# A change to a kernel

A Trainium2 kernel in raw Bass. Each change is traced through the code before it is run; then its result is given, and at the end why.

## The inputs

The reference program's inputs, by name, type and shape:

~~~text
L0_attn_x: float32 [4, 2048, 512]
L0_attn_mu_r: float32 [512]
L0_attn_mu_k: float32 [512]
L0_attn_mu_v: float32 [512]
L0_attn_wkv_w: float32 [512]
L0_attn_wkv_u: float32 [512]
L0_attn_Wr: float32 [512, 512]
L0_attn_Wk: float32 [512, 512]
L0_attn_Wv: float32 [512, 512]
L0_attn_Wo: float32 [512, 512]
L0_ffn_W1: float32 [2048, 512]
L0_ffn_W2: float32 [512, 2048]
L0_ffn_W3: float32 [2048, 512]
~~~

## The kernel

This version passes the check below. Parts that the changes do not touch are left out, as marked.

~~~python
from contextlib import ExitStack
import concourse.bass as bass
import numpy as np
from concourse import mybir
B, T, C, H = 4, 2048, 512, 2048
P = 128
N = 512
CHUNKS = B * T // N
CHUNKS_PER_ROW = T // N
KT = C // P
TT = N // P
FT = H // P
EPS = 1e-5
START = -1e38
LAG = 2
RING = 4
RAW = 4
MIX_AHEAD = 3
HID_SLOTS = 3
FLIP_AT = 12
def unit_order():
    order = [(q, kt) for q in ("k", "v", "r") for kt in range(KT)]
    for j in range(FT):
        order += [("w1", j), ("w3", j)]
        if j >= LAG:
            order.append(("w2", j - LAG))
        c, behind = divmod(j - 5, 4)
        if behind == 0 and c >= 0:
            order.append(("wo", c))
    return order + [("w2", FT - 2), ("wo", KT - 1), ("w2", FT - 1)]
UNITS = unit_order()
UNIT_AT = {u: n for n, u in enumerate(UNITS)}
NU = len(UNITS)
PLAIN = [u for u in UNITS if u[0] != "w2"]
PLAIN_AT = {u: m for m, u in enumerate(PLAIN)}
RESIDENT = PLAIN[1::4]
RESIDENT_AT = {u: n for n, u in enumerate(RESIDENT)}
EARLY = 5
STREAMED = [u for u in UNITS if u not in RESIDENT_AT]
STREAMED_AT = {u: n for n, u in enumerate(STREAMED)}
TURNS = len(STREAMED) // RING
assert len(STREAMED) % RING == 0
POOL_COLUMNS, DVE_COLUMNS = slice(0, 224), slice(224, C)
def split_in_step(j):
    return [m for m, u in enumerate(PLAIN) if m >= 14 and (
        u[1] == j + 1 if u[0] != "wo" else (4 * u[1] + 5 if u[1] < KT - 1 else FT) == j + 1)]
def w2_split_in_step(j):
    return range(FT * j // 3, FT * (j + 1) // 3) if j < 3 else ()
def of_slot(units, slot):
    return [u for u in units if u in STREAMED_AT and STREAMED_AT[u] % RING == slot]
def build(nc, x, w_units, vectors, hadamard, identity, out):
    f32, f32r = mybir.dt.float32, mybir.dt.float32r
    ALU, ACT = mybir.AluOpType, mybir.ActivationFunctionType
    split = nc.dram_tensor("split_units", [NU, P, 2 * C], f32, kind="Internal").ap()
# ... lines 55 to 57 left out
    with ctx:
        def sb(name, shape, dt=f32, stack=ctx):
            return stack.enter_context(nc.sbuf_tensor(name, shape, dt))
        def sem(name):
            return ctx.enter_context(nc.semaphore(name))
        ident = sb("ident", [P, P])
        had = sb("had", [P, P])
        vec = sb("vec", [P, 5, KT])
# ... lines 66 to 78 left out
        banks = [ctx.enter_context(nc.psum_tensor(f"bank{i}", [P, N], f32)) for i in range(4)]
        acc = [ctx.enter_context(nc.psum_tensor(f"acc{i}", [P, C], f32)) for i in range(TT)]
        xn = sb("xn", [P, TT, C])
        xt = sb("xt", [P, KT, N + 1])
        xs = sb("xs", [P, 2, KT, N], f32r)
        mixf = [sb(f"mixf{i}", [P, N]) for i in range(MIX_AHEAD)]
        mix = [sb(f"mix{i}", [P, 2, N], f32r) for i in range(MIX_AHEAD)]
        kvr = sb("kvr", [P, 3, KT, N])
        hidf = [sb(f"hidf{i}", [P, N]) for i in range(HID_SLOTS)]
        hid = [sb(f"hid{i}", [P, 2, N], f32r) for i in range(HID_SLOTS)]
        raw = [sb(f"raw{i}", [P, C]) for i in range(RAW)]
        ring = [sb(f"ring{i}", [P, 2, C], f32r) for i in range(RING)]
        resident = [sb(f"resident{i}", [P, 2, C], f32r) for i in range(EARLY)]
        with ExitStack() as early:
            fly = [sb(f"fly{i}", [P, FT, C], f32, early) for i in range(2)]
        att = [sb(f"att{i}", [P, 2, N], f32r) for i in range(2)]
        tmp = [sb(f"tmp{i}", [P, N]) for i in range(7)]
        pab = sb("pab", [P, 3, N + 1])
        res = sb("res", [P, TT, C])
        resident += [sb(f"resident{i}", [P, 2, C], f32r) for i in range(EARLY, len(RESIDENT))]
        per = {}
        def counted(name, n):
            s = sem(name)
            per[s.name] = n
            return s
        const_loaded = sem("const_loaded")
        const_made = sem("const_made")
        decay_made = sem("decay_made")
        w2_loaded = [sem(f"w2_loaded{i}") for i in range(4)]
        raw_loaded = [sem(f"raw_loaded{i}") for i in range(RAW)]
        w2_stored = [sem(f"w2_stored{i}") for i in range(2)]
        unit_stored = [sem(f"unit_stored{i}") for i in range(RING)]
        x_loaded = counted("x_loaded", 16)
        res_loaded = counted("res_loaded", 16)
        out_stored = counted("out_stored", 16)
        slot_loaded = [counted(f"slot_loaded{i}", 16 * TURNS) for i in range(RING)]
        w2_psum = sem("w2_psum")
        w2_copied = sem("w2_copied")
        fly_dve = sem("fly_dve")
        fly_pool = sem("fly_pool")
        w2_hi, w2_lo = sem("w2_hi"), sem("w2_lo")
        unit_hi, unit_lo = sem("unit_hi"), sem("unit_lo")
        unit_done = counted("unit_done", NU)
        rkv_bank = counted("rkv_bank", 9)
        xt_psum = counted("xt_psum", KT)
# ... lines 124 to 147 left out
        def wait(eng, s, t, k):
            value = t * per[s.name] + k
            if not isinstance(value, int) or value > 0:
                eng.wait_ge(s, value)
        def wait_unit(eng, t, unit):
            wait(eng, unit_done, t, UNIT_AT[unit] + 1)
        def wait_item(eng, t, n):
            wait(eng, unit_done, t, n + 1 if n >= 0 else n + 13 - NU)
        block = ctx.enter_context(nc.Block())
        def over_chunks(eng, chunk):
            chunk(0)
            with eng.Fori(1, CHUNKS - 1) as t:
                chunk(t)
            chunk(CHUNKS - 1)
        def is_last(t):
            return isinstance(t, int) and t == CHUNKS - 1
        @block.sync
        def _(sp):
            def rows(a, t):
                return a[bass.ds(t * N, N), :].rearrange("(t p) c -> p t c", p=P)
            def load_x(t):
                wait(sp, xt_psum, t - 1, KT)
                sp.dma_start(xn[:, :, :], rows(x, t)).then_inc(x_loaded, 16)
            def load_residual(t):
                if isinstance(t, int) and t == 0:
                    sp.wait_ge(w2_lo, FT)
                wait(sp, out_stored, t - 1, 16)
                sp.dma_start(res[:, :, :], rows(x, t)).then_inc(res_loaded, 16)
            def store(t):
                wait(sp, out_ready, t, TT)
                sp.dma_start(rows(out, t), res[:, :, :]).then_inc(out_stored, 16)
            def load_unit(t, unit):
                n = STREAMED_AT[unit]
                wait(sp, unit_done, t, UNIT_AT[STREAMED[n - RING]] + 1 - (NU if n < RING else 0))
                sp.dma_start(ring[n % RING][:, :, :].bitcast(f32),
                             split[UNIT_AT[unit]].rearrange("p (a c) -> p a c", a=2))\
                    .then_inc(slot_loaded[n % RING], 16)
            def load_raw(m):
                if m >= RAW:
                    sp.wait_ge(unit_lo, m + 1 - RAW)
                name, i = PLAIN[m]
                sp.dma_start(raw[m % RAW][:, :], w_units[name][i]).then_inc(raw_loaded[m % RAW], 16)
            def store_w2(j):
                sp.wait_ge(w2_lo, j + 1)
                sp.dma_start(split[UNIT_AT["w2", j]].rearrange("p (a c) -> p a c", a=2),
                             att[j % 2][:, :, :].bitcast(f32)).then_inc(w2_stored[j % 2], 16)
            def first_chunk():
                for n, unit in enumerate(UNITS):
                    if unit[0] == "w1":
                        for j in w2_split_in_step(unit[1]):
                            store_w2(j)
                    if unit[0] == "w2":
                        i, j = STREAMED_AT[unit], unit[1]
                        sp.wait_ge(w2_stored[j % 2], 16 * (j // 2 + 1))
                        stored = of_slot([u for u in PLAIN if UNIT_AT[u] < n], i % RING)
                        sp.wait_ge(unit_stored[i % RING], 16 * len(stored))
                        load_unit(0, unit)
                        continue
                    m = PLAIN_AT[unit]
                    sp.wait_ge(unit_lo, m + 1)
                    if unit in STREAMED_AT:
                        sp.dma_start(split[n].rearrange("p (a c) -> p a c", a=2),
                                     ring[STREAMED_AT[unit] % RING][:, :, :].bitcast(f32))\
                            .then_inc(unit_stored[STREAMED_AT[unit] % RING], 16)
                    if m + RAW < len(PLAIN):
                        load_raw(m + RAW)
                    if unit == ("w1", 1):
                        load_x(1)
                    if unit == ("w1", 6):
                        load_residual(0)
            def chunk(t):
                for n, unit in enumerate(STREAMED):
                    load_unit(t, unit)
                    if n == 4 and not is_last(t):
                        load_x(t + 1)
                    if n == 9:
                        store(t - 1)
                    if n == 20:
                        load_residual(t)
            sp.dma_start(xn[:, :, :], rows(x, 0)).then_inc(x_loaded, 16)
            sp.dma_start(ident[:, :], identity).then_inc(const_loaded, 16)
            sp.dma_start(vec[:, :, :], vectors).then_inc(const_loaded, 16)
            for m in range(RAW):
                load_raw(m)
            sp.dma_start(had[:, :], hadamard).then_inc(const_loaded, 16)
            for i in range(4):
                sp.dma_start(fly[0][:, 4 * i:4 * i + 4, :],
                             w_units["w2"][4 * i:4 * i + 4].rearrange("j p c -> p j c")).then_inc(w2_loaded[i], 16)
            first_chunk()
            for i in range(RING):
                sp.wait_ge(unit_stored[i], 16 * len(of_slot(PLAIN, i)))
            with sp.Fori(1, CHUNKS - 1) as t:
                chunk(t)
            chunk(CHUNKS - 1)
            store(CHUNKS - 1)
            wait(sp, out_stored, CHUNKS - 1, 16)
        def butterflies(eng, done, half_stage, cols):
            stage, difference = divmod(half_stage, 2)
            h = 2 ** stage
            view = "p (g two h) c -> p g two h c"
            src, dst = (fly[(stage + i) % 2][:, :, :].rearrange(view, two=2, h=h) for i in (1, 0))
            if not stage:
                eng.wait_ge(w2_copied, FT)
            elif not difference:
                eng.wait_ge(done, 2 * stage)
            for g in range(FT // (2 * h)):
                last = eng.tensor_tensor(dst[:, g, difference, :, cols], src[:, g, 0, :, cols],
                                         src[:, g, 1, :, cols], ALU.subtract if difference else ALU.add)
            last.then_inc(done, 1)
        @block.gpsimd
        def _(pool):
            def inverse_root(t):
                wait(pool, var_ready, t, 1)
                pool.tensor_tensor(rstd[:, :], var_eps[:, :], half[:, :], ALU.pow).then_inc(rstd_ready, 1)
            pool.wait_ge(const_made, 1)
            inverse_root(0)
            for i in range(8):
                butterflies(pool, fly_pool, i, POOL_COLUMNS)
            inverse_root(1)
            with pool.Fori(2, CHUNKS) as t:
                inverse_root(t)
        @block.tensor
        def _(pe):
            def weights(t, unit):
                first = isinstance(t, int) and t == 0
                if first and unit in PLAIN_AT:
                    pe.wait_ge(unit_lo, PLAIN_AT[unit] + 1)
                if unit in RESIDENT_AT:
                    return resident[RESIDENT_AT[unit]]
                n = STREAMED_AT[unit]
                w2 = of_slot([("w2", j) for j in range(FT)], n % RING)
                if first and unit in w2:
                    pe.wait_ge(slot_loaded[n % RING], 16 * (w2.index(unit) + 1))
                elif not first:
                    wait(pe, slot_loaded[n % RING], t, 16 * (n // RING + 1 + len(w2) - TURNS))
                return ring[n % RING]
            def transposes(t, kts, into):
                wait(pe, xn_ready, t, TT)
                for kt in kts:
                    for tt in range(TT):
                        last = pe.transpose(banks[into + kt % 2][:, tt * P:(tt + 1) * P],
                                            xn[:, tt, kt * P:(kt + 1) * P], ident[:, :])
                    last.then_inc(xt_psum, 1)
# ... lines 291 to 345 left out
            def ffn_down(t, j):
                wait(pe, hid_hi, t, j + 1)
                wait(pe, hid_lo, t, j + 1)
                down(t, ("w2", j), hid[j % HID_SLOTS], first=j == 0, final=j == FT - 1)
            def att_down(t, c):
                wait(pe, att_hi, t, c + 1)
                wait(pe, att_lo, t, c + 1)
                down(t, ("wo", c), att[c % 2])
            def chunk(t):
                for n in range(12):
                    rkv_item(t, n)
                for j in range(FT):
                    up(t, j)
                    if j in (FLIP_AT, FLIP_AT + 1) and not is_last(t):
                        wait(pe, hid_full, t, j)
                        transposes(t + 1, (0, 1) if j == FLIP_AT else (2, 3), 2 - 2 * (j % 2))
                    if j >= LAG:
                        ffn_down(t, j - LAG)
                    if j >= 5 and j % 4 == 1:
                        att_down(t, (j - 5) // 4)
                ffn_down(t, FT - 2)
                att_down(t, KT - 1)
                ffn_down(t, FT - 1)
            pe.wait_ge(const_loaded, 48)
            transposes(0, (0, 1), 2)
            transposes(0, (2, 3), 0)
            for j in range(FT):
                pe.wait_ge(w2_loaded[j // 4], 16)
                if j >= TT:
                    pe.wait_ge(w2_copied, j + 1 - TT)
                pe.matmul(acc[j % TT][:, :], had[:, :], fly[0][:, j, :], start=True, stop=True).then_inc(w2_psum, 1)
            over_chunks(pe, chunk)
        @block.scalar
        def _(act):
            def mix_first(t, n):
                q, kt = divmod(n, KT)
                if n == 0:
                    wait(act, xt_copied, t, KT)
                    wait(act, shift_ready, t, 1)
                wait(act, mix_lo, t, n + 1 - MIX_AHEAD)
                act.activation(mixf[n % MIX_AHEAD][:, :], xt[:, kt, 0:N], ACT.Copy,
                               scale=one_less_mu[:, q, kt:kt + 1]).then_inc(mix_prev, 1)
            def mix_second(t, n):
                wait(act, mix_full, t, n + 1)
                wait_item(act, t, n - MIX_AHEAD)
                act.activation(mix[n % MIX_AHEAD][:, 0, :], mixf[n % MIX_AHEAD][:, :],
                               ACT.Copy).then_inc(mix_hi, 1)
            def evacuate(t, q):
                for m in range(KT):
                    if m < KT - 1:
                        wait(act, rkv_bank, t, 3 * q + m + 1)
                    else:
                        wait_item(act, t, 4 * q + 3)
                    if q == 0 and m == 0:
                        wait(act, att_full, t - 1, KT)
                    act.activation(kvr[:, q, m, :], banks[m][:, :], ACT.Tanh if q == 2 else ACT.Copy,
                                   scale=0.5 if q == 2 else 1.0).then_inc(kvr_ready, 1)
            def copy_xt(t, kts, bank):
                wait(act, shift_ready, t, 1)
                for kt in kts:
                    wait(act, xt_psum, t, kt + 1)
                    act.activation(xt[:, kt, 1:N + 1], banks[bank + kt % 2][:, :],
                                   ACT.Copy).then_inc(xt_copied, 1)
            def split_hi(m):
                unit = PLAIN[m]
                act.wait_ge(raw_loaded[m % RAW], 16 * (m // RAW + 1))
                if unit in RESIDENT_AT:
                    dst = resident[RESIDENT_AT[unit]]
                    if RESIDENT_AT[unit] == EARLY:
                        act.wait_ge(w2_lo, FT)
                else:
                    n = STREAMED_AT[unit]
                    dst = ring[n % RING]
                    if n >= RING:
                        act.wait_ge(unit_done, UNIT_AT[STREAMED[n - RING]] + 1)
                        stored = of_slot([u for u in PLAIN[:m]], n % RING)
                        act.wait_ge(unit_stored[n % RING], 16 * len(stored))
                act.activation(dst[:, 0, :], raw[m % RAW][:, :], ACT.Copy,
                               scale=0.5 if unit[0] == "wo" else 1.0).then_inc(unit_hi, 1)
            def split_w2_hi(j):
                if j == 0:
                    act.wait_ge(fly_dve, 8)
                    act.wait_ge(fly_pool, 8)
                if j >= 2:
                    act.wait_ge(w2_stored[j % 2], 16 * (j // 2))
                act.activation(att[j % 2][:, 0, :], fly[1][:, j, :], ACT.Copy).then_inc(w2_hi, 1)
            def exponentials(t, c):
                for i, a in enumerate((0, 1, 4, 5)):
                    wait(act, exp_arg, t, 4 * c + i + 1)
                    act.activation(tmp[a][:, :], tmp[a][:, :], ACT.Exp).then_inc(wkv_exp, 1)
            def chunk(t):
                first = isinstance(t, int) and t == 0
                wait(act, unit_done, t, UNIT_AT[("w3", FT - 1)] + 1 - NU)
                for kt in range(KT):
                    act.activation(xs[:, 0, kt, :], xt[:, kt, 1:N + 1], ACT.Copy).then_inc(xs_hi, 1)
                mix_first(t, MIX_AHEAD)
                for n in range(12):
                    if n % KT == KT - 1:
                        evacuate(t, n // KT)
                    if n + MIX_AHEAD < 12:
                        mix_second(t, n + MIX_AHEAD)
                    if n + MIX_AHEAD + 1 < 12:
                        mix_first(t, n + MIX_AHEAD + 1)
                    if first and n + RAW < 14:
                        split_hi(n + RAW)
                exponentials(t, 0)
                for j in range(FT):
                    f = hidf[j % HID_SLOTS]
                    wait_unit(act, t, ("w1", j))
                    wait(act, hid_lo, t, j + 1 - HID_SLOTS)
                    act.activation(f[:, :], banks[2 * (j % 2)][:, :], ACT.Tanh, scale=0.5)\
                        .then_inc(gate_tanh, 1)
                    if j in (FLIP_AT, FLIP_AT + 1) and not is_last(t):
                        copy_xt(t + 1, (0, 1) if j == FLIP_AT else (2, 3), 2 - 2 * (j % 2))
                    wait(act, hid_full, t, j + 1)
                    wait(act, unit_done, t, UNIT_AT[("w2", (j - HID_SLOTS) % FT)] + 1
                         - (NU if j < HID_SLOTS else 0))
                    act.activation(hid[j % HID_SLOTS][:, 0, :], f[:, :], ACT.Copy).then_inc(hid_hi, 1)
                    if first:
                        for m in split_in_step(j):
                            split_hi(m)
                        for i in w2_split_in_step(j):
                            split_w2_hi(i)
                    c, stage = divmod(j + 1, 4)
                    if stage == 0 and c < KT:
                        exponentials(t, c)
                    if stage == 3:
                        wait(act, att_full, t, c + 1)
                        if first and c < 2:
                            act.wait_ge(w2_stored[c], 8 * FT)
                        wait(act, unit_done, t, UNIT_AT[("wo", (c - 2) % KT)] + 1 - (NU if c < 2 else 0))
                        act.activation(att[c % 2][:, 0, :], tmp[6][:, :], ACT.Copy).then_inc(att_hi, 1)
                if not is_last(t):
                    mix_first(t + 1, 0)
                    for n in range(MIX_AHEAD):
                        if n + 1 < MIX_AHEAD:
                            mix_first(t + 1, n + 1)
                        mix_second(t + 1, n)
            act.wait_ge(const_loaded, 48)
            act.activation(exp_w[:, :], vec[:, 3, :], ACT.Exp).then_inc(decay_made, 1)
            act.wait_ge(decay_made, 1)
            act.activation(decay[:, :], exp_w[:, :], ACT.Copy, scale=-1.0).then_inc(decay_made, 1)
            for m in range(2):
                split_hi(m)
            act.wait_ge(const_made, 2)
            copy_xt(0, (0, 1), 2)
            copy_xt(0, (2, 3), 0)
            mix_first(0, 0)
            for n in range(MIX_AHEAD):
                if n + 1 < MIX_AHEAD:
                    mix_first(0, n + 1)
                mix_second(0, n)
            for m in range(2, RAW):
                split_hi(m)
            for j in range(FT):
                act.wait_ge(w2_psum, j + 1)
                act.activation(fly[1][:, j, :], acc[j % TT][:, :], ACT.Copy,
                               scale=0.5 / float(np.sqrt(H))).then_inc(w2_copied, 1)
            over_chunks(act, chunk)
        @block.vector
        def _(dve):
            steps = [0, 0]
            def step(ins):
                steps[0] += 1
                ins.then_inc(vec_step, 1)
                return steps[0]
            def wait_step(base, k):
                dve.wait_ge(vec_step, base + k)
            def token_stats(t, tt):
                if tt == 0:
                    wait(dve, x_loaded, t, 16)
                return step(dve.bn_stats(stats[:, tt, :], xn[:, tt, :]))
            def token_mean_var(tt):
                return step(dve.bn_aggr(mean_var[:, tt, :], stats[:, tt, :]))
            def add_eps(base, ready):
                wait_step(base, ready)
                dve.tensor_scalar(var_eps[:, :], mean_var[:, :, 1], EPS, None, ALU.add).then_inc(var_ready, 1)
            def normalise(t, tt):
                wait(dve, rstd_ready, t, 1)
                dve.tensor_scalar(xn[:, tt, :], xn[:, tt, :], mean_var[:, tt, 0:1], rstd[:, tt:tt + 1],
                                  ALU.subtract, ALU.mult).then_inc(xn_ready, 1)
            def mix_item(t, n):
                q, kt = divmod(n, KT)
                f = mixf[n % MIX_AHEAD]
                wait(dve, mix_prev, t, n + 1)
                dve.scalar_tensor_tensor(f[:, :], xt[:, kt, 1:N + 1], vec[:, q, kt:kt + 1], f[:, :],
                                         ALU.mult, ALU.add).then_inc(mix_full, 1)
            def mix_rest(t, n):
                f, m = mixf[n % MIX_AHEAD], mix[n % MIX_AHEAD]
                wait(dve, mix_hi, t, n + 1)
                dve.tensor_tensor(m[:, 1, :], f[:, :], m[:, 0, :].bitcast(f32), ALU.subtract)\
                    .then_inc(mix_lo, 1)
            def mix_items(t, first, end):
                mix_item(t, first)
                for n in range(first + 1, end):
                    mix_item(t, n)
                    mix_rest(t, n - 1)
                mix_rest(t, end - 1)
            def shift(t):
                dve.tensor_scalar(xt[:, :, 0:1], xt[:, :, N:N + 1],
                                  keep[:, bass.ds(t, 1)], None, ALU.mult).then_inc(shift_ready, 1)
            def wkv(t, base, c, stage, at):
# ... lines 548 to 583 left out
                else:
# ... lines 585 to 594 left out
                    dve.scalar_tensor_tensor(tmp[6][:, :], th, 1.0, tmp[6][:, :], ALU.add,
                                             ALU.mult).then_inc(att_full, 1)
            def att_rest(t, c):
                wait(dve, att_hi, t, c + 1)
                dve.tensor_tensor(att[c % 2][:, 1, :], tmp[6][:, :], att[c % 2][:, 0, :].bitcast(f32),
                                  ALU.subtract).then_inc(att_lo, 1)
            def split_lo(m):
                unit = PLAIN[m]
                dst = resident[RESIDENT_AT[unit]] if unit in RESIDENT_AT else ring[STREAMED_AT[unit] % RING]
                dve.wait_ge(unit_hi, m + 1)
                dve.scalar_tensor_tensor(dst[:, 1, :], raw[m % RAW][:, :], 0.5 if unit[0] == "wo" else 1.0,
                                         dst[:, 0, :].bitcast(f32), ALU.mult, ALU.subtract).then_inc(unit_lo, 1)
            def split_w2_lo(j):
                dve.wait_ge(w2_hi, j + 1)
                dve.tensor_tensor(att[j % 2][:, 1, :], fly[1][:, j, :], att[j % 2][:, 0, :].bitcast(f32),
                                  ALU.subtract).then_inc(w2_lo, 1)
            def chunk(t):
                steps[0] = 0
                first = isinstance(t, int) and t == 0
# ... lines 614 to 618 left out
                for n in range(MIX_AHEAD, 12):
# ... lines 620 to 622 left out
                    if n == 7:
                        for kt in range(KT):
                            wait(dve, xs_hi, t, kt + 1)
                            dve.tensor_tensor(xs[:, 1, kt, :], xt[:, kt, 1:N + 1],
                                              xs[:, 0, kt, :].bitcast(f32), ALU.subtract).then_inc(xs_lo, 1)
                    if first:
                        split_lo(n + RAW - MIX_AHEAD)
                        if n >= 4:
                            butterflies(dve, fly_dve, n - 4, DVE_COLUMNS)
                if first:
                    split_lo(13)
                    dve.wait_ge(fly_pool, 8)
                    dve.wait_ge(fly_dve, 8)
                wkv(t, base, 0, 0, at)
                for j in range(FT):
                    f, h, b = hidf[j % HID_SLOTS], hid[j % HID_SLOTS], 2 * (j % 2)
                    wait(dve, gate_tanh, t, j + 1)
                    g = step(dve.scalar_tensor_tensor(f[:, :], f[:, :], 1.0, banks[b][:, :], ALU.add, ALU.mult))
                    wait_unit(dve, t, ("w3", j))
                    wait_step(base, g)
                    dve.tensor_tensor(f[:, :], f[:, :], banks[b + 1][:, :], ALU.mult).then_inc(hid_full, 1)
                    if first:
                        for m in split_in_step(j):
                            split_lo(m)
                        for i in w2_split_in_step(j):
                            split_w2_lo(i)
                    c, stage = divmod(j + 1, 4)
                    if stage == 0:
                        att_rest(t, c - 1)
# ... lines 652 to 685 left out
            step(dve.memset(keep3[:, :].rearrange("p (s a) -> p s a", a=3)[:, 0:CHUNKS + 1:rows, :], 0.0))
            step(dve.memset(reset3[:, :].rearrange("p (s a) -> p s a", a=3)[:, 0:CHUNKS + 1:rows, 0], START))
            step(dve.memset(carry[:, :, 0], START))
            dve.wait_ge(const_loaded, 48)
            dve.tensor_scalar(one_less_mu[:, :, :], vec[:, 0:3, :], -1.0, 1.0, ALU.mult, ALU.add)\
                .then_inc(const_made, 1)
            dve.wait_ge(decay_made, 2)
            for tt in range(TT):
                wait_step(0, token_stats(0, tt))
                done = token_mean_var(tt)
            add_eps(0, done)
            for tt in range(TT):
                normalise(0, tt)
            dve.memset(xt[:, :, 0], 0.0).then_inc(shift_ready, 1)
            steps[1] = steps[0]
            for m in range(2):
                split_lo(m)
            mix_items(0, 0, MIX_AHEAD)
            for m in range(2, RAW):
                split_lo(m)
            over_chunks(dve, chunk)
STEPS = 15 * KT + FT + 2 * TT
def _square_units(w):
    return np.ascontiguousarray(w.T).reshape(KT, P, C)
def _up_units(w):
    return np.ascontiguousarray(w.reshape(FT, P, KT, P).transpose(0, 3, 2, 1)).reshape(FT, P, KT * P)
def kernel(L0_attn_x, L0_attn_mu_r, L0_attn_mu_k, L0_attn_mu_v, L0_attn_wkv_w, L0_attn_wkv_u,
# ... lines 713 to 721 left out
    vectors = np.stack([np.asarray(v).reshape(KT, P).T for v in
                        (L0_attn_mu_k, L0_attn_mu_v, L0_attn_mu_r, L0_attn_wkv_w, L0_attn_wkv_u)], axis=1)
    hadamard = np.ones((1, 1), np.float32)
    while len(hadamard) < P:
        hadamard = np.block([[hadamard, hadamard], [hadamard, -hadamard]])
# ... lines 727 to 733 left out
    ap = {n: nc.dram_tensor(n, a.shape, mybir.dt.from_np(a.dtype), kind="ExternalInput").ap()
          for n, a in arrays.items()}
    out = nc.dram_tensor("out", (B * T, C), mybir.dt.float32, kind="ExternalOutput").ap()
# ... lines 737 to 741 left out
~~~

## The check

Each version is built for the chip and then run in the instruction-level simulator with its race detector on. The run must end, and the outputs must be finite and agree with the reference within bounds. A version can fail by a data race, a semaphore race, a deadlock, NaN or inf, wrong values, a read of memory that it has not written, or a refusal by the build. The simulator fills memory that was never written with NaN and refuses most reads of bytes that still belong to an earlier tile.

## Change 1, to the kernel above

~~~diff
--- before.py
+++ after.py
@@ -31,23 +31,27 @@
 UNITS = unit_order()
 UNIT_AT = {u: n for n, u in enumerate(UNITS)}
 NU = len(UNITS)
-PLAIN = [u for u in UNITS if u[0] != "w2"]
-PLAIN_AT = {u: m for m, u in enumerate(PLAIN)}
-RESIDENT = PLAIN[1::4]
+RESIDENT = [u for u in UNITS if u[0] != "w2"][1::4]
 RESIDENT_AT = {u: n for n, u in enumerate(RESIDENT)}
-EARLY = 5
+EARLY = RESIDENT[:4]
 STREAMED = [u for u in UNITS if u not in RESIDENT_AT]
 STREAMED_AT = {u: n for n, u in enumerate(STREAMED)}
 TURNS = len(STREAMED) // RING
 assert len(STREAMED) % RING == 0
-POOL_COLUMNS, DVE_COLUMNS = slice(0, 224), slice(224, C)
+SPLIT_AHEAD = 4
+BY_POOL = [u for u in UNITS[12:] if u[0] in ("w2", "w3")]
+BY_DVE = [u for u in UNITS if u not in BY_POOL]
+RAW_ORDER = [u for u in UNITS if u[0] != "w2"]
+STORED = [u for u in UNITS if u not in EARLY]
+POOL_COLUMNS, DVE_COLUMNS = slice(0, 304), slice(304, C)
+def in_slot(units, slot):
+    return [u for u in units if u not in EARLY and UNIT_AT[u] % RING == slot]
 def split_in_step(j):
-    return [m for m, u in enumerate(PLAIN) if m >= 14 and (
-        u[1] == j + 1 if u[0] != "wo" else (4 * u[1] + 5 if u[1] < KT - 1 else FT) == j + 1)]
-def w2_split_in_step(j):
-    return range(FT * j // 3, FT * (j + 1) // 3) if j < 3 else ()
-def of_slot(units, slot):
-    return [u for u in units if u in STREAMED_AT and STREAMED_AT[u] % RING == slot]
+    return [u for u in units_of_step(j + 1) if UNIT_AT[u] >= 14]
+def units_of_step(j):
+    return [u for u in UNITS[12:] if (
+        j == (u[1] if u[0] in ("w1", "w3") else min(u[1] + LAG, FT) if u[0] == "w2"
+              else min(4 * u[1] + 5, FT)))]
 def build(nc, x, w_units, vectors, hadamard, identity, out):
     f32, f32r = mybir.dt.float32, mybir.dt.float32r
     ALU, ACT = mybir.AluOpType, mybir.ActivationFunctionType
@@ -84,29 +88,33 @@
         mixf = [sb(f"mixf{i}", [P, N]) for i in range(MIX_AHEAD)]
         mix = [sb(f"mix{i}", [P, 2, N], f32r) for i in range(MIX_AHEAD)]
         kvr = sb("kvr", [P, 3, KT, N])
-        hidf = [sb(f"hidf{i}", [P, N]) for i in range(HID_SLOTS)]
+        hidf = [sb(f"hidf{i}", [P, N]) for i in range(HID_SLOTS - 1)]
         hid = [sb(f"hid{i}", [P, 2, N], f32r) for i in range(HID_SLOTS)]
         raw = [sb(f"raw{i}", [P, C]) for i in range(RAW)]
         ring = [sb(f"ring{i}", [P, 2, C], f32r) for i in range(RING)]
-        resident = [sb(f"resident{i}", [P, 2, C], f32r) for i in range(EARLY)]
+        res = sb("res", [P, TT, C])
+        resident = [sb(f"resident{i}", [P, 2, C], f32r) for i in range(len(EARLY))]
         with ExitStack() as early:
             fly = [sb(f"fly{i}", [P, FT, C], f32, early) for i in range(2)]
         att = [sb(f"att{i}", [P, 2, N], f32r) for i in range(2)]
         tmp = [sb(f"tmp{i}", [P, N]) for i in range(7)]
         pab = sb("pab", [P, 3, N + 1])
-        res = sb("res", [P, TT, C])
-        resident += [sb(f"resident{i}", [P, 2, C], f32r) for i in range(EARLY, len(RESIDENT))]
+        hidf.append(sb(f"hidf{HID_SLOTS - 1}", [P, N]))
+        resident += [sb(f"resident{i}", [P, 2, C], f32r) for i in range(len(EARLY), len(RESIDENT))]
         per = {}
         def counted(name, n):
             s = sem(name)
             per[s.name] = n
             return s
-        const_loaded = sem("const_loaded")
+        ident_loaded = sem("ident_loaded")
+        vec_loaded = sem("vec_loaded")
+        had_loaded = sem("had_loaded")
         const_made = sem("const_made")
         decay_made = sem("decay_made")
+        x0_loaded = [sem(f"x0_loaded{i}") for i in range(TT)]
         w2_loaded = [sem(f"w2_loaded{i}") for i in range(4)]
         raw_loaded = [sem(f"raw_loaded{i}") for i in range(RAW)]
-        w2_stored = [sem(f"w2_stored{i}") for i in range(2)]
+        late_loaded = sem("late_loaded")
         unit_stored = [sem(f"unit_stored{i}") for i in range(RING)]
         x_loaded = counted("x_loaded", 16)
         res_loaded = counted("res_loaded", 16)
@@ -116,8 +124,8 @@
         w2_copied = sem("w2_copied")
         fly_dve = sem("fly_dve")
         fly_pool = sem("fly_pool")
-        w2_hi, w2_lo = sem("w2_hi"), sem("w2_lo")
-        unit_hi, unit_lo = sem("unit_hi"), sem("unit_lo")
+        unit_hi = sem("unit_hi")
+        lo_dve, lo_pool = sem("lo_dve"), sem("lo_pool")
         unit_done = counted("unit_done", NU)
         rkv_bank = counted("rkv_bank", 9)
         xt_psum = counted("xt_psum", KT)
@@ -161,6 +169,15 @@
             chunk(CHUNKS - 1)
         def is_last(t):
             return isinstance(t, int) and t == CHUNKS - 1
+        def place(unit):
+            return resident[RESIDENT_AT[unit]] if unit in EARLY else ring[UNIT_AT[unit] % RING]
+        def source(unit):
+            return fly[1][:, unit[1], :] if unit[0] == "w2" else raw[RAW_ORDER.index(unit) % RAW][:, :]
+        def wait_split(eng, unit):
+            if unit in BY_POOL:
+                eng.wait_ge(lo_pool, BY_POOL.index(unit) + 1)
+            else:
+                eng.wait_ge(lo_dve, BY_DVE.index(unit) + 1)
         @block.sync
         def _(sp):
             def rows(a, t):
@@ -169,74 +186,64 @@
                 wait(sp, xt_psum, t - 1, KT)
                 sp.dma_start(xn[:, :, :], rows(x, t)).then_inc(x_loaded, 16)
             def load_residual(t):
-                if isinstance(t, int) and t == 0:
-                    sp.wait_ge(w2_lo, FT)
                 wait(sp, out_stored, t - 1, 16)
                 sp.dma_start(res[:, :, :], rows(x, t)).then_inc(res_loaded, 16)
             def store(t):
                 wait(sp, out_ready, t, TT)
                 sp.dma_start(rows(out, t), res[:, :, :]).then_inc(out_stored, 16)
-            def load_unit(t, unit):
-                n = STREAMED_AT[unit]
-                wait(sp, unit_done, t, UNIT_AT[STREAMED[n - RING]] + 1 - (NU if n < RING else 0))
-                sp.dma_start(ring[n % RING][:, :, :].bitcast(f32),
-                             split[UNIT_AT[unit]].rearrange("p (a c) -> p a c", a=2))\
-                    .then_inc(slot_loaded[n % RING], 16)
             def load_raw(m):
                 if m >= RAW:
-                    sp.wait_ge(unit_lo, m + 1 - RAW)
-                name, i = PLAIN[m]
+                    wait_split(sp, RAW_ORDER[m - RAW])
+                name, i = RAW_ORDER[m]
                 sp.dma_start(raw[m % RAW][:, :], w_units[name][i]).then_inc(raw_loaded[m % RAW], 16)
-            def store_w2(j):
-                sp.wait_ge(w2_lo, j + 1)
-                sp.dma_start(split[UNIT_AT["w2", j]].rearrange("p (a c) -> p a c", a=2),
-                             att[j % 2][:, :, :].bitcast(f32)).then_inc(w2_stored[j % 2], 16)
             def first_chunk():
                 for n, unit in enumerate(UNITS):
-                    if unit[0] == "w1":
-                        for j in w2_split_in_step(unit[1]):
-                            store_w2(j)
-                    if unit[0] == "w2":
-                        i, j = STREAMED_AT[unit], unit[1]
-                        sp.wait_ge(w2_stored[j % 2], 16 * (j // 2 + 1))
-                        stored = of_slot([u for u in PLAIN if UNIT_AT[u] < n], i % RING)
-                        sp.wait_ge(unit_stored[i % RING], 16 * len(stored))
-                        load_unit(0, unit)
-                        continue
-                    m = PLAIN_AT[unit]
-                    sp.wait_ge(unit_lo, m + 1)
-                    if unit in STREAMED_AT:
+                    wait_split(sp, unit)
+                    if unit not in EARLY:
                         sp.dma_start(split[n].rearrange("p (a c) -> p a c", a=2),
-                                     ring[STREAMED_AT[unit] % RING][:, :, :].bitcast(f32))\
-                            .then_inc(unit_stored[STREAMED_AT[unit] % RING], 16)
-                    if m + RAW < len(PLAIN):
-                        load_raw(m + RAW)
+                                     ring[n % RING][:, :, :].bitcast(f32)).then_inc(unit_stored[n % RING], 16)
+                    if unit in RAW_ORDER and RAW_ORDER.index(unit) + RAW < len(RAW_ORDER):
+                        load_raw(RAW_ORDER.index(unit) + RAW)
                     if unit == ("w1", 1):
                         load_x(1)
                     if unit == ("w1", 6):
                         load_residual(0)
             def chunk(t):
+                second = isinstance(t, int) and t == 1
                 for n, unit in enumerate(STREAMED):
-                    load_unit(t, unit)
+                    if second and n < RING:
+                        wait(sp, unit_done, 0, UNIT_AT[in_slot(UNITS, n)[-1]] + 1)
+                    else:
+                        wait(sp, unit_done, t, UNIT_AT[STREAMED[n - RING]] + 1 - (NU if n < RING else 0))
+                    sp.dma_start(ring[n % RING][:, :, :].bitcast(f32),
+                                 split[UNIT_AT[unit]].rearrange("p (a c) -> p a c", a=2))\
+                        .then_inc(slot_loaded[n % RING], 16)
+                    if second and n < len(RESIDENT) - len(EARLY):
+                        late = RESIDENT[len(EARLY) + n]
+                        sp.dma_start(resident[len(EARLY) + n][:, :, :].bitcast(f32),
+                                     split[UNIT_AT[late]].rearrange("p (a c) -> p a c", a=2))\
+                            .then_inc(late_loaded, 16)
                     if n == 4 and not is_last(t):
                         load_x(t + 1)
                     if n == 9:
                         store(t - 1)
                     if n == 20:
                         load_residual(t)
-            sp.dma_start(xn[:, :, :], rows(x, 0)).then_inc(x_loaded, 16)
-            sp.dma_start(ident[:, :], identity).then_inc(const_loaded, 16)
-            sp.dma_start(vec[:, :, :], vectors).then_inc(const_loaded, 16)
-            for m in range(RAW):
-                load_raw(m)
-            sp.dma_start(had[:, :], hadamard).then_inc(const_loaded, 16)
+            sp.dma_start(ident[:, :], identity).then_inc(ident_loaded, 16)
+            for tt in range(TT):
+                sp.dma_start(xn[:, tt, :], x[tt * P:(tt + 1) * P, :]).then_inc(x0_loaded[tt], 16)
+            sp.dma_start(had[:, :], hadamard).then_inc(had_loaded, 16)
+            sp.dma_start(vec[:, :, :], vectors).then_inc(vec_loaded, 16)
             for i in range(4):
                 sp.dma_start(fly[0][:, 4 * i:4 * i + 4, :],
                              w_units["w2"][4 * i:4 * i + 4].rearrange("j p c -> p j c")).then_inc(w2_loaded[i], 16)
+            for m in range(RAW):
+                load_raw(m)
             first_chunk()
             for i in range(RING):
-                sp.wait_ge(unit_stored[i], 16 * len(of_slot(PLAIN, i)))
-            with sp.Fori(1, CHUNKS - 1) as t:
+                sp.wait_ge(unit_stored[i], 16 * len(in_slot(UNITS, i)))
+            chunk(1)
+            with sp.Fori(2, CHUNKS - 1) as t:
                 chunk(t)
             chunk(CHUNKS - 1)
             store(CHUNKS - 1)
@@ -263,23 +270,29 @@
             inverse_root(0)
             for i in range(8):
                 butterflies(pool, fly_pool, i, POOL_COLUMNS)
-            inverse_root(1)
+            for i, unit in enumerate(BY_POOL):
+                pool.wait_ge(unit_hi, UNIT_AT[unit] + 1)
+                if unit == ("w2", 0):
+                    pool.wait_ge(fly_dve, 8)
+                    pool.wait_ge(fly_pool, 8)
+                pool.tensor_tensor(place(unit)[:, 1, :], source(unit), place(unit)[:, 0, :].bitcast(f32),
+                                   ALU.subtract).then_inc(lo_pool, 1)
+                if unit == [u for u in split_in_step(TT + 2) if u in BY_POOL][-1]:
+                    inverse_root(1)
             with pool.Fori(2, CHUNKS) as t:
                 inverse_root(t)
         @block.tensor
         def _(pe):
             def weights(t, unit):
-                first = isinstance(t, int) and t == 0
-                if first and unit in PLAIN_AT:
-                    pe.wait_ge(unit_lo, PLAIN_AT[unit] + 1)
+                if isinstance(t, int) and t == 0:
+                    wait_split(pe, unit)
+                    return place(unit)
                 if unit in RESIDENT_AT:
+                    if isinstance(t, int) and t == 1 and unit not in EARLY:
+                        pe.wait_ge(late_loaded, 16 * (len(RESIDENT) - len(EARLY)))
                     return resident[RESIDENT_AT[unit]]
                 n = STREAMED_AT[unit]
-                w2 = of_slot([("w2", j) for j in range(FT)], n % RING)
-                if first and unit in w2:
-                    pe.wait_ge(slot_loaded[n % RING], 16 * (w2.index(unit) + 1))
-                elif not first:
-                    wait(pe, slot_loaded[n % RING], t, 16 * (n // RING + 1 + len(w2) - TURNS))
+                wait(pe, slot_loaded[n % RING], t - 1, 16 * (n // RING + 1))
                 return ring[n % RING]
             def transposes(t, kts, into):
                 wait(pe, xn_ready, t, TT)
@@ -366,9 +379,10 @@
                 ffn_down(t, FT - 2)
                 att_down(t, KT - 1)
                 ffn_down(t, FT - 1)
-            pe.wait_ge(const_loaded, 48)
+            pe.wait_ge(ident_loaded, 16)
             transposes(0, (0, 1), 2)
             transposes(0, (2, 3), 0)
+            pe.wait_ge(had_loaded, 16)
             for j in range(FT):
                 pe.wait_ge(w2_loaded[j // 4], 16)
                 if j >= TT:
@@ -406,29 +420,20 @@
                     wait(act, xt_psum, t, kt + 1)
                     act.activation(xt[:, kt, 1:N + 1], banks[bank + kt % 2][:, :],
                                    ACT.Copy).then_inc(xt_copied, 1)
-            def split_hi(m):
-                unit = PLAIN[m]
-                act.wait_ge(raw_loaded[m % RAW], 16 * (m // RAW + 1))
-                if unit in RESIDENT_AT:
-                    dst = resident[RESIDENT_AT[unit]]
-                    if RESIDENT_AT[unit] == EARLY:
-                        act.wait_ge(w2_lo, FT)
-                else:
-                    n = STREAMED_AT[unit]
-                    dst = ring[n % RING]
-                    if n >= RING:
-                        act.wait_ge(unit_done, UNIT_AT[STREAMED[n - RING]] + 1)
-                        stored = of_slot([u for u in PLAIN[:m]], n % RING)
-                        act.wait_ge(unit_stored[n % RING], 16 * len(stored))
-                act.activation(dst[:, 0, :], raw[m % RAW][:, :], ACT.Copy,
-                               scale=0.5 if unit[0] == "wo" else 1.0).then_inc(unit_hi, 1)
-            def split_w2_hi(j):
-                if j == 0:
+            def split_hi(unit):
+                n = UNIT_AT[unit]
+                if unit[0] == "w2":
                     act.wait_ge(fly_dve, 8)
                     act.wait_ge(fly_pool, 8)
-                if j >= 2:
-                    act.wait_ge(w2_stored[j % 2], 16 * (j // 2))
-                act.activation(att[j % 2][:, 0, :], fly[1][:, j, :], ACT.Copy).then_inc(w2_hi, 1)
+                else:
+                    m = RAW_ORDER.index(unit)
+                    act.wait_ge(raw_loaded[m % RAW], 16 * (m // RAW + 1))
+                before = in_slot(UNITS[:n], n % RING)
+                if unit not in EARLY and before:
+                    act.wait_ge(unit_done, UNIT_AT[before[-1]] + 1)
+                    act.wait_ge(unit_stored[n % RING], 16 * len(before))
+                act.activation(place(unit)[:, 0, :], source(unit), ACT.Copy,
+                               scale=0.5 if unit[0] == "wo" else 1.0).then_inc(unit_hi, 1)
             def exponentials(t, c):
                 for i, a in enumerate((0, 1, 4, 5)):
                     wait(act, exp_arg, t, 4 * c + i + 1)
@@ -446,8 +451,8 @@
                         mix_second(t, n + MIX_AHEAD)
                     if n + MIX_AHEAD + 1 < 12:
                         mix_first(t, n + MIX_AHEAD + 1)
-                    if first and n + RAW < 14:
-                        split_hi(n + RAW)
+                    if first and n < 10:
+                        split_hi(UNITS[n + SPLIT_AHEAD])
                 exponentials(t, 0)
                 for j in range(FT):
                     f = hidf[j % HID_SLOTS]
@@ -462,17 +467,13 @@
                          - (NU if j < HID_SLOTS else 0))
                     act.activation(hid[j % HID_SLOTS][:, 0, :], f[:, :], ACT.Copy).then_inc(hid_hi, 1)
                     if first:
-                        for m in split_in_step(j):
-                            split_hi(m)
-                        for i in w2_split_in_step(j):
-                            split_w2_hi(i)
+                        for unit in split_in_step(j):
+                            split_hi(unit)
                     c, stage = divmod(j + 1, 4)
                     if stage == 0 and c < KT:
                         exponentials(t, c)
                     if stage == 3:
                         wait(act, att_full, t, c + 1)
-                        if first and c < 2:
-                            act.wait_ge(w2_stored[c], 8 * FT)
                         wait(act, unit_done, t, UNIT_AT[("wo", (c - 2) % KT)] + 1 - (NU if c < 2 else 0))
                         act.activation(att[c % 2][:, 0, :], tmp[6][:, :], ACT.Copy).then_inc(att_hi, 1)
                 if not is_last(t):
@@ -481,12 +482,10 @@
                         if n + 1 < MIX_AHEAD:
                             mix_first(t + 1, n + 1)
                         mix_second(t + 1, n)
-            act.wait_ge(const_loaded, 48)
+            act.wait_ge(vec_loaded, 16)
             act.activation(exp_w[:, :], vec[:, 3, :], ACT.Exp).then_inc(decay_made, 1)
             act.wait_ge(decay_made, 1)
             act.activation(decay[:, :], exp_w[:, :], ACT.Copy, scale=-1.0).then_inc(decay_made, 1)
-            for m in range(2):
-                split_hi(m)
             act.wait_ge(const_made, 2)
             copy_xt(0, (0, 1), 2)
             copy_xt(0, (2, 3), 0)
@@ -495,12 +494,12 @@
                 if n + 1 < MIX_AHEAD:
                     mix_first(0, n + 1)
                 mix_second(0, n)
-            for m in range(2, RAW):
-                split_hi(m)
             for j in range(FT):
                 act.wait_ge(w2_psum, j + 1)
                 act.activation(fly[1][:, j, :], acc[j % TT][:, :], ACT.Copy,
                                scale=0.5 / float(np.sqrt(H))).then_inc(w2_copied, 1)
+            for unit in UNITS[:SPLIT_AHEAD]:
+                split_hi(unit)
             over_chunks(act, chunk)
         @block.vector
         def _(dve):
@@ -512,8 +511,10 @@
             def wait_step(base, k):
                 dve.wait_ge(vec_step, base + k)
             def token_stats(t, tt):
-                if tt == 0:
-                    wait(dve, x_loaded, t, 16)
+                if isinstance(t, int) and t == 0:
+                    dve.wait_ge(x0_loaded[tt], 16)
+                elif tt == 0:
+                    wait(dve, x_loaded, t - 1, 16)
                 return step(dve.bn_stats(stats[:, tt, :], xn[:, tt, :]))
             def token_mean_var(tt):
                 return step(dve.bn_aggr(mean_var[:, tt, :], stats[:, tt, :]))
@@ -598,16 +599,13 @@
                 wait(dve, att_hi, t, c + 1)
                 dve.tensor_tensor(att[c % 2][:, 1, :], tmp[6][:, :], att[c % 2][:, 0, :].bitcast(f32),
                                   ALU.subtract).then_inc(att_lo, 1)
-            def split_lo(m):
-                unit = PLAIN[m]
-                dst = resident[RESIDENT_AT[unit]] if unit in RESIDENT_AT else ring[STREAMED_AT[unit] % RING]
-                dve.wait_ge(unit_hi, m + 1)
-                dve.scalar_tensor_tensor(dst[:, 1, :], raw[m % RAW][:, :], 0.5 if unit[0] == "wo" else 1.0,
-                                         dst[:, 0, :].bitcast(f32), ALU.mult, ALU.subtract).then_inc(unit_lo, 1)
-            def split_w2_lo(j):
-                dve.wait_ge(w2_hi, j + 1)
-                dve.tensor_tensor(att[j % 2][:, 1, :], fly[1][:, j, :], att[j % 2][:, 0, :].bitcast(f32),
-                                  ALU.subtract).then_inc(w2_lo, 1)
+            def split_lo(unit):
+                if unit in BY_POOL:
+                    return
+                dve.wait_ge(unit_hi, UNIT_AT[unit] + 1)
+                dve.scalar_tensor_tensor(place(unit)[:, 1, :], source(unit), 0.5 if unit[0] == "wo" else 1.0,
+                                         place(unit)[:, 0, :].bitcast(f32), ALU.mult,
+                                         ALU.subtract).then_inc(lo_dve, 1)
             def chunk(t):
                 steps[0] = 0
                 first = isinstance(t, int) and t == 0
@@ -626,11 +624,11 @@
                             dve.tensor_tensor(xs[:, 1, kt, :], xt[:, kt, 1:N + 1],
                                               xs[:, 0, kt, :].bitcast(f32), ALU.subtract).then_inc(xs_lo, 1)
                     if first:
-                        split_lo(n + RAW - MIX_AHEAD)
+                        split_lo(UNITS[n + SPLIT_AHEAD - MIX_AHEAD])
                         if n >= 4:
                             butterflies(dve, fly_dve, n - 4, DVE_COLUMNS)
                 if first:
-                    split_lo(13)
+                    split_lo(UNITS[13])
                     dve.wait_ge(fly_pool, 8)
                     dve.wait_ge(fly_dve, 8)
                 wkv(t, base, 0, 0, at)
@@ -642,10 +640,8 @@
                     wait_step(base, g)
                     dve.tensor_tensor(f[:, :], f[:, :], banks[b + 1][:, :], ALU.mult).then_inc(hid_full, 1)
                     if first:
-                        for m in split_in_step(j):
-                            split_lo(m)
-                        for i in w2_split_in_step(j):
-                            split_w2_lo(i)
+                        for unit in split_in_step(j):
+                            split_lo(unit)
                     c, stage = divmod(j + 1, 4)
                     if stage == 0:
                         att_rest(t, c - 1)
@@ -686,7 +682,7 @@
             step(dve.memset(keep3[:, :].rearrange("p (s a) -> p s a", a=3)[:, 0:CHUNKS + 1:rows, :], 0.0))
             step(dve.memset(reset3[:, :].rearrange("p (s a) -> p s a", a=3)[:, 0:CHUNKS + 1:rows, 0], START))
             step(dve.memset(carry[:, :, 0], START))
-            dve.wait_ge(const_loaded, 48)
+            dve.wait_ge(vec_loaded, 16)
             dve.tensor_scalar(one_less_mu[:, :, :], vec[:, 0:3, :], -1.0, 1.0, ALU.mult, ALU.add)\
                 .then_inc(const_made, 1)
             dve.wait_ge(decay_made, 2)
@@ -698,11 +694,9 @@
                 normalise(0, tt)
             dve.memset(xt[:, :, 0], 0.0).then_inc(shift_ready, 1)
             steps[1] = steps[0]
-            for m in range(2):
-                split_lo(m)
             mix_items(0, 0, MIX_AHEAD)
-            for m in range(2, RAW):
-                split_lo(m)
+            for unit in UNITS[:SPLIT_AHEAD]:
+                split_lo(unit)
             over_chunks(dve, chunk)
 STEPS = 15 * KT + FT + 2 * TT
 def _square_units(w):
~~~

### Trace

1. Hunks in order.
 - Constants: `EARLY = RESIDENT[:4]`; `BY_POOL`, `BY_DVE`, `RAW_ORDER` and `in_slot` replace `PLAIN` and `of_slot`. Pool butterfly columns become 0:304.
 - Allocation: `res` moves ahead of `fly`, `hidf[2]` moves under it, and early residents go from 5 to 4.
 - Semaphores: `const_loaded` is split in three; `x0_loaded[tt]`, `late_loaded`, `lo_dve` and `lo_pool` are new.
 - SP: in chunk 0 every non-early unit is stored from the ring; `chunk(1)` is peeled and carries late resident loads.
 - Pool: w3/w2 low parts, with `inverse_root(1)` among them.
 - PE: new `weights`; separate `ident` and `had` waits.
 - ACT, DVE: `split_hi`/`split_lo` take units; w2 goes straight to the ring.

2. Unit numbers. k, v, r are 0..11; w1 0 = 12, w3 0 = 13, w1 1 = 14, w3 1 = 15, w1 2 = 16, w3 2 = 17, w2 0 = 18, wo 0 = 28, wo 3 = 62, w2 15 = 63; NU = 64. Resident units are every fourth non-w2 unit, 12 in all; STREAMED has 52, TURNS 13. EARLY is units 1, 5, 9, 13. The eight others begin with w3 2 (unit 17).

3. Space per partition. The listed tensors up to `fly`: 1104 (ident, had, vec) + xn 8192 + xt 8208 + xs 16384 + mixf 6144 + mix 12288 + kvr 24576 + hidf 4096 + hid 12288 + raw 8192 + ring 16384 + res 8192 + resident 16384 + fly 65536 = 207968. The Trainium skill's SBUF page gives about 208 KiB usable, leaving about 4,900 bytes for the omitted small tensors, whose sizes are not printed. Under `fly`: att 8192 + tmp 14336 + pab 6156 + hidf[2] 2048 + residents 32768 = 63500, below 65536. No refusal is shown.

4. Is `hidf[2]` written while `fly` lives? Its offset is about 28700 to 30750, inside `fly[0]`. ACT first writes it at j = 2. At j = 1 ACT runs `split_hi(("w2", 0))`, which waits `fly_dve` and `fly_pool` at 8. The last stage reads `fly[0]` and writes `fly[1]`, so `fly[0]` is dead by then. `att` and `tmp` also lie within `fly[0]`. Those two waits close it.

5. Do the ring waits of chunk 0 deadlock? ACT at j splits step j+1; each unit n needs its slot's predecessor done and stored.
 - j = 0: 14 needs 10, 15 needs 11; both are r items.
 - j = 1: 16 needs 12; 17 has no predecessor, since 1, 5, 9, 13 are early; 18 needs 14, already awaited by the tanh at j = 1.
 - j = 2: 21 needs 17, done before `hid_full` 3.
 - j = 4: 28 needs 24 (w2 2), run by PE right after `up(4)` with `hid` 2 already made at j = 2.
 - j = 6: 32 needs 28 (wo 0), which PE issues before `up(6)`.
 - j = 12: 54 needs 50 (w2 10), behind the transposes of chunk 1; these need `xn_ready`.
 - j = 15: 61 needs 57, 62 needs 58, 63 needs 59; all precede the final downs.
 SP waits `wait_split` in the same order and then refills `raw`, with four ahead. No cycle appears in the printed lines.

6. Can `inverse_root(1)` block Pool's later splits? It follows w2 5 (unit 34), and w3 8 comes behind it. It needs `var_ready` of chunk 1 from DVE by step 7. The DVE lines that call `add_eps` are left out, so this is not decided here; the placement by `TT + 2` shows no contradiction.

7. Counts. `lo_dve` is raised in the order of BY_DVE: units 0..3, then 4..12, then the steps; unit 13 returns early because Pool makes it. `lo_pool` follows BY_POOL, starting with 13. `unit_hi` follows UNITS. `raw` slots are refilled only after `wait_split`, which follows both halves. Pool operands are SBUF throughout.

8. Startup. `xn[:, tt, :]` gets rows tt*128 onward and DVE waits `x0_loaded[tt]`. `x_loaded` now starts with chunk 1, matched by `wait(dve, x_loaded, t - 1, 16)`. `ident` and `had` are awaited by PE, `vec` by ACT and DVE. `load_residual(0)` no longer overlays `fly`.

9. Ring loads in chunk 1: SP has waited every `unit_stored`, and for n < 4 waits the last unit of each slot (60..63) done. PE's `wait(pe, slot_loaded[n % RING], t - 1, 16 * (n // RING + 1))` starts at 16 for t = 1 and reaches 208, which matches TURNS = 13.

10. Late residents: who writes them before PE reads? They are no longer made in chunk 0; `place` sends unit 17 to ring slot 1 and SP stores it. In SP's `chunk(1)` a DMA writes `resident[4 + n]` for n = 0..7, each raising `late_loaded` by 16, total 128. SP itself has waited all splits, so the old `fly` bytes below are free. The write side is sound.

11. Which line makes PE wait? Only `if isinstance(t, int) and t == 1 and unit not in EARLY:` followed by `pe.wait_ge(late_loaded, ...)`. PE is driven by `over_chunks(pe, chunk)`, unchanged: `chunk(0)`, then `with eng.Fori(1, CHUNKS - 1) as t: chunk(t)`, then `chunk(15)`. CHUNKS is 16. So t is an int only for 0 and 15; iteration 1 runs inside the loop with a loop value, for which the code's own `is_last` uses `isinstance(t, int)` as the test. SP peels `chunk(1)`; PE does not. The condition is false on every call, and the wait is never emitted.

12. Does anything else order the read? The first unguarded read is w3 2, `resident[4]`, at j = 2 of t = 1. PE waits `slot_loaded` counts there, which are raised by other DMAs on the SP queue. SP never waits `late_loaded`, and the omitted PE lines are untouched by the diff, so they cannot name this new semaphore. Might a later `slot_loaded` stand in? The DMA page of the Trainium skill does say that a semaphore write lands after earlier writes of the same SDMA engine, but also that completion is not FIFO per issuing engine and that only a DMA's own completion semaphore is the ordering an author has. No semaphore edge leads from the late DMA to PE's matmul.

13. Forecast. The chunk 0 handoffs hold where printed. In chunk 1 the matmuls of w3 2 and the seven other late residents read bytes that a DMA writes with no wait between. Timing probably lets the data land first, so values may look right, yet the race detector should report the DMA write against the PE read on any schedule. Remaining doubt: whether the detector credits same-queue DMA order.

Verdict before the run: it fails with a data race (chance of passing: 10 in 100).

### Result

The version passed the check.

## Why change 1 passed

A near version deadlocked:

~~~text
DeadlockException: Deadlock detected!
simulate(): machine quiescent with 55 timeline(s) still parked — deadlock:
  core 0 I-1510: parked on SemWait { wait: SyncWait { sync_type: semaphore, id: 134, ant_name: Some("lo_dve"), wait_mode: sem_ge_imm, wait_value: Some(23), wait_reg: None }, receive_overhead_ns: 29 }
  core 0 I-1528: parked on DeviceAc
~~~

From that version to this one:

~~~diff
--- before.py
+++ after.py
@@ -212,7 +212,8 @@
                 second = isinstance(t, int) and t == 1
                 for n, unit in enumerate(STREAMED):
-                    before = UNIT_AT[STREAMED[n - RING]] + 1 if n >= RING else (
-                        0 if second else UNIT_AT[STREAMED[n - RING]] + 1 - NU)
-                    wait(sp, unit_done, t, before)
+                    if second and n < RING:
+                        wait(sp, unit_done, 0, UNIT_AT[in_slot(UNITS, n)[-1]] + 1)
+                    else:
+                        wait(sp, unit_done, t, UNIT_AT[STREAMED[n - RING]] + 1 - (NU if n < RING else 0))
                     sp.dma_start(ring[n % RING][:, :, :].bitcast(f32),
                                  split[UNIT_AT[unit]].rearrange("p (a c) -> p a c", a=2))\
@@ -277,5 +278,6 @@
                 pool.tensor_tensor(place(unit)[:, 1, :], source(unit), place(unit)[:, 0, :].bitcast(f32),
                                    ALU.subtract).then_inc(lo_pool, 1)
-            inverse_root(1)
+                if unit == [u for u in split_in_step(TT + 2) if u in BY_POOL][-1]:
+                    inverse_root(1)
             with pool.Fori(2, CHUNKS) as t:
                 inverse_root(t)
~~~

The easiest place to break is `inverse_root(1)` on Pool. PE at j = 12 runs `transposes(t + 1, ...)`, which waits `xn_ready`; `normalise` on DVE waits `rstd_ready`, which Pool raises in `inverse_root(1)`.

In the near version that call came after every `BY_POOL` split. The last of these, w2 15, needs `unit_hi` 64, which ACT reaches only after later steps of chunk 0, and those need DVE and PE. The message fits: `lo_dve` 23 is w1 9 (units 0 to 12 are 13, w1 1 to w1 5 make 18, wo 0 is 19, w1 6 to w1 9 end at 23). DVE makes it at j = 8, so DVE likely stopped before that, in omitted `normalise` calls. The line `if unit == [u for u in split_in_step(TT + 2) if u in BY_POOL][-1]:` places the call after w2 5, whose high half ACT makes at j = 6. The other hunk only loosens SP's wait from 64 to 61 through 64.

PE never emits the `late_loaded` wait. Likely order comes from `slot_loaded`: before w3 2, PE waits for w1 2, streamed index 12, issued on SP after all eight late loads. Both kinds span 128 partitions, so k = 16, and the skill page's strongly ordered increment lands after earlier writes of each engine.

On a chip. No chip run of this version is shown, and a pass in the simulator leaves that open.

The trace in hindsight. Step 12 failed. It quoted the strongly ordered write, then set it aside: "No semaphore edge leads from the late DMA to PE's matmul." It did not work out which `slot_loaded` wait precedes the read. Unit 16 minus the four residents before it gives streamed index 12; SP issues late loads after indices 0 to 7 only. PE waits `slot_loaded[0]` at 64, and the reload wait on `unit_done` keeps one load per slot in flight. The 16 increments come from the same 16 engines that wrote the late data, so the page's rule covers it; its "not FIFO" warning concerns a later DMA on fewer engines.

Step 11 is right that the wait is absent, but the claim of step 13, a report "on any schedule", assumed how the detector treats queue order. Step 6 visited the spot the near version broke, yet did not trace the cycle through `rstd_ready`, `xn_ready` and `unit_hi`. Step 4 credits ACT's two waits at j = 1 with guarding `tmp` too, but `exponentials(t, 0)` writes `tmp` before the loop over j; the printed guard there is DVE's own `fly_pool` and `fly_dve` waits ahead of `wkv(t, base, 0, 0, at)`.

To carry over. When a load's own wait is never emitted, check whether the reader already waits the full count of a later DMA from the same queue that spans the same 16 engines. When a call is placed among in-order splits, trace who needs its result before the remaining splits can run.
